# A change to a kernel

A Trainium2 kernel in Tile for eight cores. Each change is traced through the code before it is run; then its result is given, and at the end why.

## The inputs

From the reference program:

~~~python
kernel_name = 'mk_seq_preln_d1_jaxref_r8_8ba3ef'
~~~

The reference program's inputs, by name, type and shape, before any split over the cores:

~~~text
L0_attn_x: bfloat16 [4, 1024, 128]
L0_attn_Wq: bfloat16 [128, 128]
L0_attn_bq: bfloat16 [128]
L0_attn_Wk: bfloat16 [128, 128]
L0_attn_bk: bfloat16 [128]
L0_attn_Wv: bfloat16 [128, 128]
L0_attn_bv: bfloat16 [128]
L0_attn_Wo: bfloat16 [128, 128]
L0_attn_bo: bfloat16 [128]
L0_ffn_Wg: bfloat16 [128, 8]
L0_ffn_Ws1: bfloat16 [128, 256]
L0_ffn_Ws3: bfloat16 [128, 256]
L0_ffn_Ws2: bfloat16 [256, 128]
L0_ffn_We1: bfloat16 [8, 128, 256]
L0_ffn_We3: bfloat16 [8, 128, 256]
L0_ffn_We2: bfloat16 [8, 256, 128]
~~~

## The kernel

This version passes the check below.

~~~python
from contextlib import ExitStack
import ml_dtypes
import numpy as np
from concourse import bass, mybir
BF = mybir.dt.bfloat16
FH = mybir.dt.float16
F32 = mybir.dt.float32
ACT = mybir.ActivationFunctionType
ALU = mybir.AluOpType
ENG = mybir.EngineType
EPS = 1e-5
H, NS = 16, 4
MASKED = -60000.0
SCALE = 1.0 / float(np.sqrt(8.0))
def input_shard_spec():
    return {"L0_attn_x": (("core_a", "core_b"), None, None)}
def kernel(tc, ins, outs):
    nc = tc.nc
    out = outs[0]
    x = ins["L0_attn_x"]
    par = nc.gpsimd.partition_id() & 1
    par_pe = {}
    k = np.arange(128)[:, None]
    i = np.arange(64)[None, :]
    masks = np.stack([np.where(k <= 2 * i + p, 0.0, MASKED) for p in range(2)], 0).astype(np.float16)
    mask_d = nc.inline_tensor(masks, name="causal_masks")
    hm = np.zeros((128, H, 128), np.float16)
    for h in range(H):
        hm[8 * h : 8 * h + 8, h, :] = 1.0
    hm_d = nc.inline_tensor(hm, name="head_masks")
    eyes = np.stack([np.eye(128, dtype=ml_dtypes.bfloat16).view(np.float16), np.eye(128, dtype=np.float16)], 1)
    id_d = nc.inline_tensor(eyes, name="idents_bf_fh")
    sel = np.zeros((128, 8, 128), np.float16)
    for e in range(8):
        sel[e, e, :] = 1.0
    sel_d = nc.inline_tensor(sel, name="expert_sel")
    with ExitStack() as st:
        cp = st.enter_context(tc.sbuf_pool(name="const", bufs=1))
        wk = st.enter_context(tc.sbuf_pool(name="work", bufs=2))
        pp = st.enter_context(tc.sbuf_pool(name="probs", bufs=8))
        sm = st.enter_context(tc.sbuf_pool(name="small", bufs=4))
        psS = st.enter_context(tc.psum_pool(name="psS", bufs=3))
        psA = st.enter_context(tc.psum_pool(name="psA", bufs=1))
        tl = st.enter_context(tc.sbuf_pool(name="tail", bufs=8))
        x4 = st.enter_context(tc.sbuf_pool(name="x2", bufs=NS))
        x_sb = cp.tile([128, 8, 128], BF, name="x_sb")
        xv = x[0].rearrange("(s p) d -> p s d", p=128)
        idents = cp.tile([128, 2, 128], FH, name="idents")
        ident, idh = idents[:, 0, :].bitcast(BF), idents[:, 1, :]
        wraw = cp.tile([128, 4, 128], BF, name="wraw")
        bqk = cp.tile([128, 2], BF, name="bqk")
        hmask = cp.tile([128, H, 128], FH, name="hmask")
        bvo = cp.tile([128, 2, 128], BF, name="bvo")
        cmask = cp.tile([128, 64], FH, name="cmask")
        xq = cp.tile([128, NS, 128], BF, name="xq")
        wg = cp.tile([128, 8], BF, name="wg")
        esel = cp.tile([128, 8, 128], FH, name="esel")
        wgtw = [cp.tile([128, 128], FH, name=f"wgtw{j}") for j in range(NS)]
        w1 = cp.tile([128, 9, 256], BF, name="w1")
        w3 = cp.tile([128, 9, 256], BF, name="w3")
        w2 = cp.tile([128, 9, 2, 128], BF, name="w2")
        def attn_in(nm):
            return ins["L0_attn_" + nm]
        def ffn_in(nm):
            return ins["L0_ffn_" + nm]
        nc.sync.dma_start(out=x_sb[:, 0:2, :], in_=xv[:, 0:2, :])
        nc.scalar.dma_start(out=idents[:], in_=id_d[:, :, :])
        nc.sync.dma_start(out=wraw[:, 0, :], in_=attn_in("Wq")[:, :])
        nc.scalar.dma_start(out=wraw[:, 1, :], in_=attn_in("Wk")[:, :])
        nc.sync.dma_start(out=hmask[:, 0:8, :], in_=hm_d[:, 0:8, :])
        nc.sync.dma_start(out=bqk[:, 0:1], in_=attn_in("bq")[:, None])
        nc.sync.dma_start(out=bqk[:, 1:2], in_=attn_in("bk")[:, None])
        nc.gpsimd.dma_start(out=cmask[:], in_=mask_d[bass.ds(par, 1), :, :].rearrange("o k i -> (o k) i"))
        nc.sync.dma_start(out=x_sb[:, 2:4, :], in_=xv[:, 2:4, :])
        nc.sync.dma_start(out=wraw[:, 2, :], in_=attn_in("Wv")[:, :])
        nc.sync.dma_start(out=bvo[:, 0, :], in_=attn_in("bv")[None, :].to_broadcast([128, 128]))
        nc.sync.dma_start(out=hmask[:, 8:16, :], in_=hm_d[:, 8:16, :])
        nc.sync.dma_start(out=x_sb[:, 4:8, :], in_=xv[:, 4:8, :])
        nc.sync.dma_start(out=wraw[:, 3, :], in_=attn_in("Wo")[:, :])
        nc.sync.dma_start(out=bvo[:, 1, :], in_=attn_in("bo")[None, :].to_broadcast([128, 128]))
        nc.gpsimd.dma_start(
            out=xq[:], in_=x[0].rearrange("(j p t) d -> p j t d", p=128, t=2)[:, :, bass.ds(par, 1), :].rearrange("p j t d -> p j (t d)")
        )
        nc.sync.dma_start(out=wg[:], in_=ffn_in("Wg")[:, :])
        nc.sync.dma_start(out=esel[:], in_=sel_d[:, :, :])
        nc.sync.dma_start(out=w1[:, 8, :], in_=ffn_in("Ws1")[:, :])
        nc.sync.dma_start(out=w3[:, 8, :], in_=ffn_in("Ws3")[:, :])
        nc.sync.dma_start(out=w2[:, 8], in_=ffn_in("Ws2").rearrange("(c f) d -> f c d", f=128))
        nc.sync.dma_start(out=w1[:, 0:8, :], in_=ffn_in("We1").rearrange("e d f -> d e f"))
        nc.sync.dma_start(out=w3[:, 0:8, :], in_=ffn_in("We3").rearrange("e d f -> d e f"))
        for c in range(2):
            nc.sync.dma_start(out=w2[:, 0:8, c, :], in_=ffn_in("We2").rearrange("e (c f) d -> c f e d", f=128)[c])
        nhalf = cp.tile([128, 8], F32, name="nhalf")
        vaug = cp.tile([128, 8, H, 9], BF, name="vaug")
        bqkf = cp.tile([128, 2], F32, name="bqkf")
        idf = cp.tile([128, 128], F32, name="idf")
        wT = cp.tile([128, 3, 128], BF, name="wT")
        woT = cp.tile([128, 128], F32, name="woT")
        epst = cp.tile([128, 1], F32, name="epst")
        xn = cp.tile([128, 8, 128], FH, name="xn")
        xT = cp.tile([128, 8, 128], FH, name="xT")
        kT = cp.tile([128, 8, 128], FH, name="kT")
        qm = [cp.tile([128, H, 128], FH, name=f"qm{j}") for j in range(NS)]
        mv = cp.tile([128, 8, 2], F32, name="mv")
        rstd = cp.tile([128, 8], F32, name="rstd")
        xb = cp.tile([128, NS, 128], F32, name="xb")
        osb = [cp.tile([128, 128], BF, name=f"osb{j}") for j in range(NS)]
        every = [cp.tile([128, 8, 128], BF, name=f"every{j}") for j in range(NS)]
        xTq = xT[:].rearrange("p s t -> p (s t)").rearrange("p (j i t) -> p j i t", j=NS, t=2)
        sched = tc.manual_schedule(engines={ENG.PE, ENG.Activation, ENG.DVE, ENG.Pool})
        st.enter_context(sched)
        qs = {}
        def bn(src, mvt):
            stt = sm.tile([128, 6], F32, name="bnst")
            nc.vector.bn_stats(stt[:], src)
            nc.vector.bn_aggr(mvt, stt[:])
        def p_stats(j):
            stt = sm.tile([128, 2, 6], F32, name="bnst2")
            for n in range(2):
                nc.vector.bn_stats(stt[:, n, :], x_sb[:, 2 * j + n, :])
            for n in range(2):
                nc.vector.bn_aggr(mv[:, 2 * j + n, :], stt[:, n, :])
        def p_rstd_pool(j):
            sl = slice(2 * j, 2 * j + 2)
            ve = sm.tile([128, 2], F32, name="ve")
            nc.vector.tensor_scalar_add(ve[:], mv[:, sl, 1], EPS)
            nc.gpsimd.tensor_tensor(rstd[:, sl], ve[:], nhalf[:, 0:2], ALU.pow)
        def p_xn(j, eng):
            for s in (2 * j, 2 * j + 1):
                eng.tensor_scalar(xn[:, s, :], x_sb[:, s, :], mv[:, s, 0:1], rstd[:, s : s + 1], ALU.subtract, ALU.mult)
        def p_xT_mm(j):
            pt = psS.tile([128, 2, 128], FH, tag="S", name="pt")
            for s in (2 * j, 2 * j + 1):
                nc.tensor.transpose(pt[:, s - 2 * j, :], xn[:, s, :], idh)
            return pt
        def p_xT_cp(j, pt):
            nc.vector.tensor_copy(xT[:, 2 * j : 2 * j + 2, :], pt[:])
        def p_qk_mm(j):
            pk = psS.tile([128, 512], F32, tag="S", name="pk")
            nc.tensor.matmul(pk[:, 0:128], wT[:, 0, :], xTq[:, j, :, bass.ds(par_pe[0], 1)], start=True, stop=True)
            nc.tensor.matmul(pk[:, 256:512], wT[:, 1, :], xT[:, 2 * j : 2 * j + 2, :], start=True, stop=True)
            return pk
        def p_qk_cp(j, pk):
            q = wk.tile([128, 128], FH, name="q")
            qs[j] = q
            nc.vector.tensor_scalar_add(q[:], pk[:, 0:128], bqkf[:, 0:1])
            kp = pk[:, 256:512].rearrange("p (s t) -> p s t", s=2)
            kt = kT[:, 2 * j : 2 * j + 2, :]
            if j < 2:
                nc.scalar.activation(kt, kp, ACT.Identity, bias=bqkf[:, 1:2])
            else:
                nc.vector.tensor_scalar_add(kt, kp, bqkf[:, 1:2])
        def p_qm(j, eng, h0, n):
            eng.tensor_tensor(qm[j][:, h0 : h0 + n, :], qs[j][:].unsqueeze(1).to_broadcast([128, n, 128]), hmask[:, h0 : h0 + n, :], ALU.mult)
        def p_v_mm(j):
            pv_ = psS.tile([128, 2, 128], F32, tag="S", name="pvp")
            for s in (2 * j, 2 * j + 1):
                nc.tensor.matmul(pv_[:, s - 2 * j, :], xT[:, s, :], wT[:, 2, :], start=True, stop=True)
            return pv_
        def p_v_cp(j, pv_):
            for s in (2 * j, 2 * j + 1):
                nc.vector.tensor_tensor(
                    vaug[:, s, :, 0:8],
                    pv_[:, s - 2 * j, :].rearrange("p (h d) -> p h d", h=H),
                    bvo[:, 0, :].rearrange("p (h d) -> p h d", h=H),
                    ALU.add,
                )
        def p_wT_mm(n):
            pw = psS.tile([128, 128], BF, tag="S", name="pw")
            nc.tensor.transpose(pw[:], wraw[:, n, :], ident)
            return pw
        def p_wT_cp(n, pw):
            nc.vector.tensor_copy(woT[:] if n == 3 else wT[:, n, :], pw[:])
        units = []
        for j in range(NS):
            order = [2 * j, 2 * j + 1] + list(range(2 * j))
            for kb in order:
                if kb == 2 * j + 1:
                    units.append((j, kb, list(range(16)), 64))
                else:
                    units.append((j, kb, list(range(8)), 0))
                    units.append((j, kb, list(range(8, 16)), 0))
        n_u = len(units)
        s_tiles, p_tiles, pv_t = {}, {}, {}
        last_of = {j: max(u for u in range(n_u) if units[u][0] == j) for j in range(NS)}
        pv_left = {j: sum(len(un[2]) for un in units if un[0] == j) for j in range(NS)}
        pv_first = {j: True for j in range(NS)}
        def e_qk(u):
            j, kb, heads, c0 = units[u]
            n = len(heads)
            s = psS.tile([128, 1024], F32, tag="S", name="S")
            s_tiles[u] = s
            for g in range(2):
                hs = heads[g * n // 2 : (g + 1) * n // 2]
                m = kb >= 2 * j
                nc.tensor.matmul(
                    s[:, 512 * g : 512 * (g + 1)], kT[:, kb, :], qm[j][:, hs[0] : hs[-1] + 1, c0:128], start=True, stop=not m
                )
                if m:
                    sv = s[:, 512 * g : 512 * (g + 1)].rearrange("p (h q) -> p h q", h=n // 2)[:, :, 0:64]
                    nc.tensor.matmul(sv, idh, cmask[:].unsqueeze(1).to_broadcast([128, n // 2, 64]), start=False, stop=True)
        def e_exp(u):
            j, kb, heads, c0 = units[u]
            n, w = len(heads), 128 - c0
            p = pp.tile([128, n, w], BF, tag="P", name="P")
            p_tiles[u] = p
            nc.scalar.activation(p[:], s_tiles.pop(u)[:].rearrange("p (h q) -> p h q", h=n), ACT.Exp, scale=SCALE)
        def e_pv(u):
            j, kb, heads, c0 = units[u]
            if j not in pv_t:
                pv_t[j] = psA.tile([128, H, 9], F32, tag="pv", name="pv")
            p = p_tiles.pop(u)
            for a, h in enumerate(heads):
                pv_left[j] -= 1
                nc.tensor.matmul(
                    pv_t[j][c0:128, h, :], p[:, a, :], vaug[:, kb, h, :], start=pv_first[j], stop=pv_left[j] == 0, skip_group_check=True
                )
                pv_first[j] = False
        x1s, x2Ts, ys = {}, {}, {}
        def misc(shape, dt, name):
            return psA.tile(shape, dt, tag="misc", name=name)
        attn = {}
        def normalise(j):
            pv = pv_t[j]
            rl = sm.tile([128, H], F32, name="rl")
            a = wk.tile([128, H, 8], F32, name="a")
            attn[j] = a
            return [
                lambda: nc.vector.reciprocal(rl[:], pv[:, :, 8]),
                lambda: nc.vector.tensor_tensor(a[:], pv[:, :, 0:8], rl[:].unsqueeze(2).to_broadcast([128, H, 8]), ALU.mult),
            ]
        def g_post(j):
            a = attn[j]
            yield []
            pt = misc([128, 128], F32, "pat")
            nc.tensor.transpose(pt[:], a[:].rearrange("p h d -> p (h d)"), idf[:])
            yield None
            aT = wk.tile([128, 128], F32, name="aT")
            yield [lambda: nc.vector.tensor_copy(aT[:], pt[:])]
            po = misc([128, 128], F32, "po")
            nc.tensor.matmul(po[:], aT[:], woT[:], start=True, stop=True)
            yield None
            x1 = tl.tile([128, 128], F32, tag="x1", name="x1")
            x1s[j] = x1
            mv2 = sm.tile([128, 2], F32, name="mv2")
            stt = sm.tile([128, 6], F32, name="bnst")
            ve = sm.tile([128, 1], F32, name="ve2")
            yield [
                lambda: nc.vector.tensor_tensor(x1[:], po[:], xb[:, j, :], ALU.add),
                lambda: nc.vector.bn_stats(stt[:], x1[:]),
                lambda: nc.vector.bn_aggr(mv2[:], stt[:]),
                lambda: nc.vector.tensor_scalar_add(ve[:], mv2[:, 1:2], EPS),
            ]
            r2 = sm.tile([128, 1], F32, name="r2")
            nc.gpsimd.tensor_tensor(r2[:], ve[:], nhalf[:, 0:1], ALU.pow)
            yield None
            xn2 = wk.tile([128, 128], FH, name="xn2")
            x2T = x4.tile([128, 9, 128], FH, tag="x2T", name="x2T")
            x2Ts[j] = x2T
            yield [lambda: nc.vector.tensor_scalar(xn2[:], x1[:], mv2[:, 0:1], r2[:], ALU.subtract, ALU.mult)]
            pt2 = misc([128, 128], FH, "pt2")
            nc.tensor.transpose(pt2[:], xn2[:], idh)
            yield None
            yield [lambda: nc.vector.tensor_copy(x2T[:, 8, :], pt2[:])]
            pg = misc([128, 8], F32, "pg")
            pgs[j] = pg
            nc.tensor.matmul(pg[:], x2T[:, 8, :], wg[:], start=True, stop=True)
            yield None
        pgs, ths = {}, {}
        def e_gate(j):
            ths[j] = sm.tile([128, 8], F32, name="th")
            nc.scalar.activation(ths[j][:], pgs.pop(j)[:], ACT.Tanh, scale=0.5)
        def topk(th, j):
            g = sm.tile([128, 8], F32, name="g")
            m8 = sm.tile([128, 8], F32, name="m8")
            den = sm.tile([128, 1], F32, name="den")
            rest = sm.tile([128, 8], F32, name="rest")
            rden = sm.tile([128, 1], F32, name="rden")
            seln = sm.tile([128, 8], F32, name="seln")
            wgt = wgtw[j][:, 0:8]
            return wgt, [
                lambda: nc.vector.tensor_scalar(g[:], th[:], 0.5, 0.5, ALU.mult, ALU.add),
                lambda: nc.vector.max(m8[:], g[:]),
                lambda: nc.vector.memset(m8[:, 2:8], -1.0),
                lambda: nc.vector.tensor_tensor(den[:], m8[:, 0:1], m8[:, 1:2], ALU.add),
                lambda: nc.vector.match_replace(rest[:], m8[:], g[:], 0.0),
                lambda: nc.vector.reciprocal(rden[:], den[:]),
                lambda: nc.vector.tensor_tensor(seln[:], g[:], rest[:], ALU.subtract),
                lambda: nc.vector.tensor_scalar(wgt, seln[:], rden[:], None, ALU.mult),
            ]
        def g_route(j):
            yield []
            yield None
            yield []
            yield None
            wgt, ops = topk(ths[j], j)
            yield ops[:4]
            yield None
            yield ops[4:]
            pwt = misc([128, 128], FH, "pwt")
            nc.tensor.transpose(pwt[:], wgtw[j][:], idh)
            yield None
            wgT = sm.tile([128, 128], FH, name="wgT")
            yield [lambda: nc.vector.tensor_copy(wgT[:], pwt[:])]
            x2T = x2Ts[j]
            for c in range(2):
                pb = misc([128, 4, 128], F32, "pb")
                for e in range(4):
                    nc.tensor.matmul(pb[:, e, :], esel[:, 4 * c + e, :], wgT[:], start=True, stop=True)
                yield None
                yield [
                    lambda pb=pb, c=c: nc.vector.tensor_tensor(
                        x2T[:, 4 * c : 4 * c + 4, :], pb[:], x2T[:, 8, :].unsqueeze(1).to_broadcast([128, 4, 128]), ALU.mult
                    )
                ]
            yield None
        def mm_h(o, j, e):
            for f in range(2):
                nc.tensor.matmul(o[:, f, :], w1[:, e, 128 * f : 128 * f + 128], x2Ts[j][:, 8, :], start=True, stop=True)
        def mm_g(o, j, e):
            for f in range(2):
                nc.tensor.matmul(o[:, f, :], w3[:, e, 128 * f : 128 * f + 128], x2Ts[j][:, e, :], start=True, stop=True)
        def mm_y(j, b, e, first, last):
            for f in range(2):
                nc.tensor.matmul(ys[j][:], b[:, f, :], w2[:, e, f, :], start=first and f == 0, stop=last and f == 1)
        prods = {}
        def wide_h(s, j, es):
            for n, e in enumerate(es):
                mm_h(s[:, n], j, e)
        def wide_g(s, j, es):
            for n, e in enumerate(es):
                mm_g(s[:, n], j, e)
        def wide_silu(h, es):
            a = tl.tile([128, len(es), 2, 128], BF, tag="tsilu", name="tsilu")
            nc.scalar.activation(a[:], h[:, 0 : len(es)], ACT.Silu)
            return a
        def wide_prod(a, g, j, es, k):
            b = tl.tile([128, len(es), 2, 128], BF, tag="tprod", name="tprod")
            nc.vector.scalar_tensor_tensor(b[:], a[:], k, g[:, 0 : len(es)], ALU.mult, ALU.mult)
            for n, e in enumerate(es):
                prods[j, e] = b[:, n]
        JOBS = ((8,), (0, 1), (2, 3), (4, 5), (6, 7))
        def phase2():
            jobs = [(j, es) for j in range(NS) for es in JOBS]
            posts.append(g_slot_post(NS - 1))
            def e_y(j, es):
                if es == JOBS[0]:
                    ys[j] = psA.tile([128, 128], F32, tag="pv", name="y")
                for e in es:
                    mm_y(j, prods[j, e], e, e == 8, e == 7)
                if es == JOBS[-1]:
                    nc.vector.scalar_tensor_tensor(osb[j][:], ys[j][:], 1.0 / 3.0, x1s[j][:], ALU.mult, ALU.add)
                    send(j)
            for op in normalise(NS - 1):
                op()
            prev = None
            for n, (j, es) in enumerate(jobs):
                s = psS.tile([128, 2, 2, 2, 128], F32, tag="S", name="hgw")
                h, g = s[:, 0], s[:, 1]
                if state["posts"] == "pe" and posts:
                    resume(posts)
                    state["posts"] = "dve"
                for i in list(pgs):
                    e_gate(i)
                wide_h(h, j, es)
                wide_g(g, j, es)
                a = wide_silu(h, es)
                if n >= 2:
                    e_y(*jobs[n - 2])
                if posts:
                    for op in resume(posts) or ():
                        op()
                    state["posts"] = "pe"
                if prev:
                    wide_prod(*prev)
                prev = (a, g, j, es, 1.0)
            assert not posts
            wide_prod(*prev)
            for n in (2, 1):
                e_y(*jobs[-n])
        ov = out.rearrange("b (j p t) d -> j p b t d", j=NS, t=2)
        def send(j):
            inc = cc.remote_dma_broadcast_einops(every[j][:], osb[j][:], remote_sem=cc.sems[j], repeat="R p f -> S p R f")
            cc.wait_inc(cc.sems[j], inc, acquire=[every[j][:]])
            nc.sync.dma_start(out=ov[j], in_=every[j][:].rearrange("p (b t) d -> p b t d", t=2))
        cc = st.enter_context(tc.collective(replica_groups=[list(range(8))], shared_outs=[e[:] for e in every], sems=NS))
        warm = cp.tile([128, 512], FH, name="warm")
        nc.vector.memset(warm[:], 0.0)
        nc.vector.memset(epst[:], EPS)
        nc.gpsimd.memset(nhalf[:], -0.5)
        nc.gpsimd.memset(vaug[:, :, :, 8:9], 1.0)
        nc.gpsimd.tensor_copy(idf[:], ident)
        for j in range(NS):
            nc.gpsimd.memset(wgtw[j][:], 0.0)
        wps = psA.tile([128, 512], F32, tag="misc", name="wps")
        def warm_up(n, w=512):
            for _ in range(n):
                nc.tensor.matmul(wps[:, 0:w], warm[:, 0:128], warm[:, 0:w], start=True, stop=True)
        warm_up(4)
        par_pe[0] = nc.tensor.partition_id() & 1
        warm_up(1)
        p_stats(0)
        sd = sm.tile([128, 2], F32, name="sd")
        nc.scalar.activation(sd[:], mv[:, 0:2, 1], ACT.Sqrt, bias=epst[:])
        nc.vector.reciprocal(rstd[:, 0:2], sd[:])
        pw = psS.tile([128, 2, 128], BF, tag="S", name="pwqk")
        for n in range(2):
            nc.tensor.transpose(pw[:, n, :], wraw[:, n, :], ident)
            warm_up(3, 128)
        nc.scalar.copy(wT[:, 0:2, :], pw[:])
        nc.scalar.preload_act_table(ACT.Exp)
        p_xn(0, nc.vector)
        pt = p_xT_mm(0)
        warm_up(4, 128)
        p_xT_cp(0, pt)
        p_stats(1)
        p_rstd_pool(1)
        nc.vector.tensor_copy(bqkf[:], bqk[:])
        pk = p_qk_mm(0)
        warm_up(4)
        p_qk_cp(0, pk)
        p_qm(0, nc.vector, 0, 4)
        p_qm(0, nc.vector, 4, 4)
        e_qk(0)
        p_xn(1, nc.vector)
        pt = p_xT_mm(1)
        p_qm(0, nc.vector, 8, 8)
        e_qk(1)
        p_xT_cp(1, pt)
        pk = p_qk_mm(1)
        e_exp(0)
        e_exp(1)
        p_qk_cp(1, pk)
        e_qk(2)
        pw = p_wT_mm(2)
        p_qm(1, nc.vector, 0, 4)
        p_qm(1, nc.vector, 4, 4)
        p_wT_cp(2, pw)
        pvp = p_v_mm(0)
        p_qm(1, nc.vector, 8, 8)
        p_stats(2)
        p_rstd_pool(2)
        p_v_cp(0, pvp)
        p_xn(2, nc.vector)
        def g_prologue():
            yield []
            pt2 = p_xT_mm(2)
            pw = p_wT_mm(3)
            yield None
            nc.gpsimd.tensor_tensor(xb[:], xq[:], bvo[:, 1, :].unsqueeze(1).to_broadcast([128, NS, 128]), ALU.add)
            yield [lambda: p_xT_cp(2, pt2), lambda: p_wT_cp(3, pw)]
            pk2 = p_qk_mm(2)
            pvp1 = p_v_mm(1)
            yield None
            yield [lambda: p_qk_cp(2, pk2), lambda: p_v_cp(1, pvp1)]
            p_qm(2, nc.gpsimd, 0, 4)
            p_qm(2, nc.gpsimd, 4, 4)
            p_qm(2, nc.gpsimd, 8, 4)
            p_qm(2, nc.gpsimd, 12, 4)
            pvp2 = p_v_mm(2)
            yield None
            yield [lambda: p_v_cp(2, pvp2), lambda: p_stats(3)]
            p_rstd_pool(3)
            yield None
            yield [lambda: p_xn(3, nc.vector)]
            pt3 = p_xT_mm(3)
            yield None
            yield [lambda: p_xT_cp(3, pt3)]
            pk3 = p_qk_mm(3)
            yield None
            yield [lambda: p_qk_cp(3, pk3)]
            p_qm(3, nc.gpsimd, 0, 4)
            pvp3 = p_v_mm(3)
            yield None
            yield [lambda: p_v_cp(3, pvp3)]
            for g in range(4, H, 4):
                p_qm(3, nc.gpsimd, g, 4)
                yield None
                yield []
            yield None
        def g_slot_post(j):
            yield from g_post(j)
            yield from g_route(j)
        def resume(queue):
            while queue:
                r = next(queue[0], "end")
                if r != "end":
                    return r
                queue.pop(0)
            return None
        def weave(streams):
            streams = [list(x) for x in streams if x]
            while streams:
                for x in streams:
                    x.pop(0)()
                streams = [x for x in streams if x]
        pros, posts = [g_prologue()], []
        pend_pv, fin = [], []
        state = {"pros": "dve", "posts": "dve"}
        def pe_phase(name, queue):
            if state[name] == "pe" and queue:
                resume(queue)
                state[name] = "dve"
                return []
            if queue:
                r = resume(queue)
                if queue:
                    state[name] = "pe"
                return r or []
            return []
        for u in range(n_u):
            if u > 1:
                e_exp(u)
            for j in list(pgs):
                e_gate(j)
            if 3 <= u + 2 < n_u:
                e_qk(u + 2)
            streams = [normalise(j) for j in fin]
            posts.extend(g_slot_post(j) for j in fin)
            fin = []
            post_ops = pe_phase("posts", posts)
            if state["posts"] == "dve" and posts:
                post_ops = pe_phase("posts", posts)
            weave([pe_phase("pros", pros)])
            weave([[f for x in streams for f in x]])
            weave([post_ops])
            fresh = any(w >= 0 and units[w][0] != units[u][0] for w in (u - 1, u - 2))
            pend_pv.append((u + (3 if fresh else 2 if u < 8 else 1), u))
            for dl, v in sorted(pend_pv):
                if dl <= u:
                    e_pv(v)
                    pend_pv.remove((dl, v))
                    if pv_left[units[v][0]] == 0 and units[v][0] < NS - 1:
                        fin.append(units[v][0])
        nc.scalar.preload_act_table_set("silu_and_others")
        for dl, v in sorted(pend_pv):
            e_pv(v)
        phase2()
~~~

## The check

Each version is built for the chip and then run in the instruction-level simulator with its race detector on. The run must end, and the outputs must be finite and agree with the reference within bounds. A version can fail by a data race, a semaphore race, a deadlock, NaN or inf, wrong values, a read of memory that it has not written, or a refusal by the build. The simulator fills memory that was never written with NaN and refuses most reads of bytes that still belong to an earlier tile. Tile gives a tile its slot at its first write; tiles of one tag take their slots in the order in which the code first writes them, while other ready work may be reordered; a deadlock over slots is found when the kernel is built.

## Change 1, to the kernel above

~~~diff
--- before.py
+++ after.py
@@ -67,9 +67,9 @@
         nc.scalar.dma_start(out=idents[:], in_=id_d[:, :, :])
         nc.sync.dma_start(out=wraw[:, 0, :], in_=attn_in("Wq")[:, :])
         nc.scalar.dma_start(out=wraw[:, 1, :], in_=attn_in("Wk")[:, :])
-        nc.sync.dma_start(out=hmask[:, 0:8, :], in_=hm_d[:, 0:8, :])
         nc.sync.dma_start(out=bqk[:, 0:1], in_=attn_in("bq")[:, None])
         nc.sync.dma_start(out=bqk[:, 1:2], in_=attn_in("bk")[:, None])
+        nc.sync.dma_start(out=hmask[:, 0:8, :], in_=hm_d[:, 0:8, :])
         nc.gpsimd.dma_start(out=cmask[:], in_=mask_d[bass.ds(par, 1), :, :].rearrange("o k i -> (o k) i"))
         nc.sync.dma_start(out=x_sb[:, 2:4, :], in_=xv[:, 2:4, :])
         nc.sync.dma_start(out=wraw[:, 2, :], in_=attn_in("Wv")[:, :])
@@ -114,12 +114,17 @@
             stt = sm.tile([128, 6], F32, name="bnst")
             nc.vector.bn_stats(stt[:], src)
             nc.vector.bn_aggr(mvt, stt[:])
+        sts = {}
+        def p_stats1(j):
+            sts[j] = sm.tile([128, 2, 6], F32, name="bnst2")
+            for n in range(2):
+                nc.vector.bn_stats(sts[j][:, n, :], x_sb[:, 2 * j + n, :])
+        def p_stats2(j):
+            for n in range(2):
+                nc.vector.bn_aggr(mv[:, 2 * j + n, :], sts[j][:, n, :])
         def p_stats(j):
-            stt = sm.tile([128, 2, 6], F32, name="bnst2")
-            for n in range(2):
-                nc.vector.bn_stats(stt[:, n, :], x_sb[:, 2 * j + n, :])
-            for n in range(2):
-                nc.vector.bn_aggr(mv[:, 2 * j + n, :], stt[:, n, :])
+            p_stats1(j)
+            p_stats2(j)
         def p_rstd_pool(j):
             sl = slice(2 * j, 2 * j + 2)
             ve = sm.tile([128, 2], F32, name="ve")
@@ -128,15 +133,17 @@
         def p_xn(j, eng):
             for s in (2 * j, 2 * j + 1):
                 eng.tensor_scalar(xn[:, s, :], x_sb[:, s, :], mv[:, s, 0:1], rstd[:, s : s + 1], ALU.subtract, ALU.mult)
-        def p_xT_mm(j):
-            pt = psS.tile([128, 2, 128], FH, tag="S", name="pt")
+        def p_slot():
+            return psS.tile([128, 2, 512], F32, tag="S", name="pro")
+        def p_xT_mm(j, slot=None):
+            pt = (slot or p_slot())[:, 0, 0:128].bitcast(FH).rearrange("p (s t) -> p s t", s=2)
             for s in (2 * j, 2 * j + 1):
                 nc.tensor.transpose(pt[:, s - 2 * j, :], xn[:, s, :], idh)
             return pt
         def p_xT_cp(j, pt):
-            nc.vector.tensor_copy(xT[:, 2 * j : 2 * j + 2, :], pt[:])
-        def p_qk_mm(j):
-            pk = psS.tile([128, 512], F32, tag="S", name="pk")
+            nc.vector.tensor_copy(xT[:, 2 * j : 2 * j + 2, :], pt)
+        def p_qk_mm(j, slot=None):
+            pk = (slot or p_slot())[:, 0, :]
             nc.tensor.matmul(pk[:, 0:128], wT[:, 0, :], xTq[:, j, :, bass.ds(par_pe[0], 1)], start=True, stop=True)
             nc.tensor.matmul(pk[:, 256:512], wT[:, 1, :], xT[:, 2 * j : 2 * j + 2, :], start=True, stop=True)
             return pk
@@ -152,8 +159,8 @@
                 nc.vector.tensor_scalar_add(kt, kp, bqkf[:, 1:2])
         def p_qm(j, eng, h0, n):
             eng.tensor_tensor(qm[j][:, h0 : h0 + n, :], qs[j][:].unsqueeze(1).to_broadcast([128, n, 128]), hmask[:, h0 : h0 + n, :], ALU.mult)
-        def p_v_mm(j):
-            pv_ = psS.tile([128, 2, 128], F32, tag="S", name="pvp")
+        def p_v_mm(j, slot=None):
+            pv_ = (slot or p_slot())[:, 1, 0:256].rearrange("p (s t) -> p s t", s=2)
             for s in (2 * j, 2 * j + 1):
                 nc.tensor.matmul(pv_[:, s - 2 * j, :], xT[:, s, :], wT[:, 2, :], start=True, stop=True)
             return pv_
@@ -365,18 +372,18 @@
                 wide_h(h, j, es)
                 wide_g(g, j, es)
                 a = wide_silu(h, es)
-                if n >= 2:
-                    e_y(*jobs[n - 2])
+                if n >= 3:
+                    e_y(*jobs[n - 3])
+                if prev:
+                    wide_prod(*prev)
+                prev = (a, g, j, es, 1.0)
                 if posts:
                     for op in resume(posts) or ():
                         op()
                     state["posts"] = "pe"
-                if prev:
-                    wide_prod(*prev)
-                prev = (a, g, j, es, 1.0)
             assert not posts
             wide_prod(*prev)
-            for n in (2, 1):
+            for n in (3, 2, 1):
                 e_y(*jobs[-n])
         ov = out.rearrange("b (j p t) d -> j p b t d", j=NS, t=2)
         def send(j):
@@ -388,10 +395,9 @@
         nc.vector.memset(warm[:], 0.0)
         nc.vector.memset(epst[:], EPS)
         nc.gpsimd.memset(nhalf[:], -0.5)
-        nc.gpsimd.memset(vaug[:, :, :, 8:9], 1.0)
-        nc.gpsimd.tensor_copy(idf[:], ident)
         for j in range(NS):
-            nc.gpsimd.memset(wgtw[j][:], 0.0)
+            nc.vector.memset(wgtw[j][:], 0.0)
+        nc.gpsimd.tensor_copy(bqkf[:], bqk[:])
         wps = psA.tile([128, 512], F32, tag="misc", name="wps")
         def warm_up(n, w=512):
             for _ in range(n):
@@ -413,67 +419,70 @@
         pt = p_xT_mm(0)
         warm_up(4, 128)
         p_xT_cp(0, pt)
-        p_stats(1)
-        p_rstd_pool(1)
-        nc.vector.tensor_copy(bqkf[:], bqk[:])
+        p_stats1(1)
         pk = p_qk_mm(0)
         warm_up(4)
         p_qk_cp(0, pk)
+        p_stats2(1)
         p_qm(0, nc.vector, 0, 4)
         p_qm(0, nc.vector, 4, 4)
+        p_rstd_pool(1)
+        nc.gpsimd.memset(vaug[:, :, :, 8:9], 1.0)
+        nc.gpsimd.tensor_copy(idf[:], ident)
         e_qk(0)
+        p_qm(0, nc.vector, 8, 8)
+        e_qk(1)
         p_xn(1, nc.vector)
         pt = p_xT_mm(1)
-        p_qm(0, nc.vector, 8, 8)
-        e_qk(1)
+        e_qk(2)
         p_xT_cp(1, pt)
         pk = p_qk_mm(1)
+        pw = p_wT_mm(2)
         e_exp(0)
         e_exp(1)
         p_qk_cp(1, pk)
-        e_qk(2)
-        pw = p_wT_mm(2)
         p_qm(1, nc.vector, 0, 4)
         p_qm(1, nc.vector, 4, 4)
+        e_qk(3)
         p_wT_cp(2, pw)
+        p_qm(1, nc.vector, 8, 8)
         pvp = p_v_mm(0)
-        p_qm(1, nc.vector, 8, 8)
+        e_qk(4)
         p_stats(2)
         p_rstd_pool(2)
         p_v_cp(0, pvp)
         p_xn(2, nc.vector)
         def g_prologue():
             yield []
-            pt2 = p_xT_mm(2)
+            yield None
+            yield []
+            slot = p_slot()
+            pt2 = p_xT_mm(2, slot)
+            pvp1 = p_v_mm(1, slot)
+            yield None
+            nc.gpsimd.tensor_tensor(xb[:], xq[:], bvo[:, 1, :].unsqueeze(1).to_broadcast([128, NS, 128]), ALU.add)
+            yield [lambda: p_xT_cp(2, pt2), lambda: p_v_cp(1, pvp1)]
+            slot = p_slot()
+            pk2 = p_qk_mm(2, slot)
+            pvp2 = p_v_mm(2, slot)
+            yield None
+            yield [lambda: p_qk_cp(2, pk2)] + [lambda g=g: p_qm(2, nc.gpsimd, g, 4) for g in range(0, H, 4)] + [
+                lambda: p_v_cp(2, pvp2),
+                lambda: p_stats(3),
+                lambda: p_rstd_pool(3),
+            ]
             pw = p_wT_mm(3)
             yield None
-            nc.gpsimd.tensor_tensor(xb[:], xq[:], bvo[:, 1, :].unsqueeze(1).to_broadcast([128, NS, 128]), ALU.add)
-            yield [lambda: p_xT_cp(2, pt2), lambda: p_wT_cp(3, pw)]
-            pk2 = p_qk_mm(2)
-            pvp1 = p_v_mm(1)
-            yield None
-            yield [lambda: p_qk_cp(2, pk2), lambda: p_v_cp(1, pvp1)]
-            p_qm(2, nc.gpsimd, 0, 4)
-            p_qm(2, nc.gpsimd, 4, 4)
-            p_qm(2, nc.gpsimd, 8, 4)
-            p_qm(2, nc.gpsimd, 12, 4)
-            pvp2 = p_v_mm(2)
-            yield None
-            yield [lambda: p_v_cp(2, pvp2), lambda: p_stats(3)]
-            p_rstd_pool(3)
-            yield None
-            yield [lambda: p_xn(3, nc.vector)]
+            yield [lambda: p_wT_cp(3, pw), lambda: p_xn(3, nc.vector)]
             pt3 = p_xT_mm(3)
             yield None
             yield [lambda: p_xT_cp(3, pt3)]
-            pk3 = p_qk_mm(3)
-            yield None
-            yield [lambda: p_qk_cp(3, pk3)]
-            p_qm(3, nc.gpsimd, 0, 4)
-            pvp3 = p_v_mm(3)
-            yield None
-            yield [lambda: p_v_cp(3, pvp3)]
-            for g in range(4, H, 4):
+            slot = p_slot()
+            pk3 = p_qk_mm(3, slot)
+            pvp3 = p_v_mm(3, slot)
+            yield None
+            yield [lambda: p_qk_cp(3, pk3), lambda: p_v_cp(3, pvp3)]
+            for g in range(0, H, 4):
                 p_qm(3, nc.gpsimd, g, 4)
                 yield None
                 yield []
@@ -513,7 +522,7 @@
                 e_exp(u)
             for j in list(pgs):
                 e_gate(j)
-            if 3 <= u + 2 < n_u:
+            if 5 <= u + 2 < n_u:
                 e_qk(u + 2)
             streams = [normalise(j) for j in fin]
             posts.extend(g_slot_post(j) for j in fin)
~~~

### Trace

1. The hunks, in order.
- The first `hmask` half loads after both `bqk` columns, on the same sync queue.
- `p_stats` splits into `p_stats1`/`p_stats2` with the dict `sts`, tag `bnst2`.
- `p_slot()` makes a `[128, 2, 512]` F32 tile in tag `S`. `p_xT_mm` and `p_qk_mm` use its bank 0, and `p_v_mm` uses bank 1, 1 KiB.
- `phase2` runs `e_y` three jobs late, and `wide_prod` comes before the post ops.
- The `wgtw` memsets move to Vector and the `bqkf` copy to GpSimd. The `vaug` ones column and `idf` are filled later.
- The start is reordered: `e_qk(2)`, `e_qk(3)` and `e_qk(4)` are issued before the loop.
- `g_prologue` is rebuilt. `p_wT_mm(3)` and `p_wT_cp(3)`, which fill `woT`, move later.
- The loop issues `e_qk(u + 2)` only from u = 3.

2. Space. A `p_slot` tile is 2·512·4 = 4096 B, two banks, the same as an `S` score tile of 1024 fp32. Three slots give 6 banks, and `pv` and `misc` add 2, so 8 of 8 as before.

3. View shapes. `[:, 0, 0:128]` is 512 B, which as FH is 256 elements, split `s=2`, `t=128`. `pk` is one full bank of 512 fp32, with outputs at 0:128 and 256:512. `pv_` is 256 fp32 in bank 1. Transposes and V products sharing a slot therefore lie in different banks. The Trainium skill's PSUM page confines what a `first_mm` clears to one bank, so neither disturbs the other.

4. Can the early `e_qk(2)` starve on slots? Tag order at the start is S0, S1, pro(1), S2, pro(qk1), pw2, S3, pro(v0), S4. S2 needs one of S0, S1 or pro(1) freed. `e_exp(0)` needs only S0, and `p_xT_cp(1, pt)` needs only pro(1), so a slot frees without any later TensorE work. pro(qk1) and pw2 take slots freed by that copy and by `e_exp(0)`/`e_exp(1)`. S3 takes the slot of pro(qk1) after `p_qk_cp(1, pk)`. pro(v0) takes the slot of pw2 after `p_wT_cp(2, pw)`. S4 takes the slot of pro(v0) after `p_v_cp(0, pvp)`, or S2's after `e_exp(2)`. No cycle appears.

5. Operands of the early scores. The units are 0 = (0, kb0, heads 0-7), 1 = (0, kb0, 8-15), 2 = (0, kb1, all), 3 and 4 = (1, kb2), 5 = (1, kb3), 6 and 7 = (1, kb0), 8 and 9 = (1, kb1), and unit 10 begins j = 2. Unit 2 reads all of `qm[0]`, after `p_qm(0, nc.vector, 8, 8)`. Unit 3 reads heads 0-7 of `qm[1]`, after both 4-head calls. Unit 4 follows `p_qm(1, nc.vector, 8, 8)`. Each has its writer earlier.

6. Moved fills. `bqkf` is copied on GpSimd before `p_qk_cp(0, pk)`, SBUF to SBUF, legal there. The `vaug` ones are written before the first `e_pv`, at u = 2. `idf` is written before any `g_post`. `nhalf` still precedes `p_rstd_pool(1)`.

7. Now the prologue generator by trip; `pe_phase` takes one yield per u. Calls in state "dve" fetch a list and set "pe"; calls in state "pe" run to a `yield None`.
- u=0: first `yield []`. u=1: `yield None`. u=2: second `yield []`.
- u=3: `p_xT_mm(2, slot)`, `p_v_mm(1, slot)`, None.
- u=4: `xb` on GpSimd, then `p_xT_cp(2)` and `p_v_cp(1)`.
- u=5: `p_qk_mm(2, slot)`, `p_v_mm(2, slot)`.
- u=6: `p_qk_cp(2)`, four `p_qm(2, ...)`, `p_v_cp(2)`, `p_stats(3)`, `p_rstd_pool(3)`.
- u=7: `pw = p_wT_mm(3)`, None.
- u=8: `p_wT_cp(3, pw)`, `p_xn(3)`.
Unit 10 is issued at u = 8, after the `qm[2]` writes of u = 6. `vaug` for kb 2 and 3 is written at u = 4, and its first reader `e_pv(3)` comes at 3 + 3 = 6. Both hold.

8. Who reads `woT`, and when? Its only writer is `p_wT_cp(3, pw)`, through `woT[:] if n == 3 else ...`. Its reader is `nc.tensor.matmul(po[:], aT[:], woT[:], start=True, stop=True)` in `g_post`. The posts must be timed the same way.

9. Post timing. For u = 2, `fresh` looks at units 1 and 0, both j = 0, so its deadline is 2 + 2 = 4. At u = 4 `e_pv(2)` brings `pv_left[0]` from 16 to 0 (8 + 8 + 16 = 32 in all), and 0 enters `fin`.
- u=5: `g_slot_post(0)` is queued; the first call takes `yield []` and sets "pe". The second call is skipped.
- u=6: the "pe" call issues the `pat` transpose and sets "dve". The `if state["posts"] == "dve" and posts` call takes the `aT` copy and sets "pe".
- u=7: the "pe" call issues the `po` matmul, reading `woT`.

10. Comparison at u = 7. `post_ops = pe_phase("posts", posts)` stands before `weave([pe_phase("pros", pros)])`. So the `po` matmul is traced at u = 7 even before `p_wT_mm(3)`, and the copy into `woT` comes only at u = 8. Can dependency tracking repair this? It orders accesses by the code's order: the read comes first, and the later copy is merely a write after a read. TensorE is also in the manual schedule, so its order is the written one. No memset or DMA touches `woT` before.

11. Check against the old prologue: its `p_wT_mm(3)` ran at u = 1 and `p_wT_cp(3, pw)` at u = 2, five trips before the `po` read. The two empty yields and the two moved stages consume that margin. `xb`, also read by the post at u = 7, was written at u = 4 and is safe.

12. Remaining places. In `phase2`, `e_y(*jobs[n - 3])` reads products stored by `wide_prod` in an earlier trip, and at most about four of the eight `tprod` buffers are in use. The final `(3, 2, 1)` covers the last three jobs. `ys` for the next j reuses `pv` after the previous `osb` op. No fault there.

13. The forecast is a certain fault on every schedule: the first output projection, for j = 0, reads all of `woT` before anything has written it. That should be reported as a read of never-written memory. The alternatives are the same read showing as NaN in `po`, or the build stumbling because `woT` has no slot before its first write; both are less likely as the first report.

Verdict before the run: it reads memory that it has not written, or goes out of bounds (chance of passing: 3 in 100).

### Result

The version read memory that it had not written, or went out of bounds.

~~~text
concourse.bass_interp.WorkerFailure: Worker process crashed during simulation: 1 (exit code 1), 2 (exit code 1), 3 (exit code 1), 4 (exit code 1), 5 (exit code 1), 6 (exit code 1), 7 (exit code 1), 8 (exit code 1)
Worker 1 raised RuntimeError: Attempt to read data for sbuf tensor woT_167 (id: 28) accessed memory that's uninitialized
(The other workers' errors are in this exception's `raised`, and on stderr.)
~~~

## Trying a fix

Steps 8 to 10 found this fault. The message's `woT_167` is `woT`: the `po` matmul at u = 7 is traced before `p_wT_cp(3, pw)` at u = 8. A repair needs that copy by u = 6; the transpose then joins u = 5.

~~~diff
--- before.py
+++ after.py
@@ -466,13 +466,14 @@
             pk2 = p_qk_mm(2, slot)
             pvp2 = p_v_mm(2, slot)
+            pw = p_wT_mm(3)
             yield None
             yield [lambda: p_qk_cp(2, pk2)] + [lambda g=g: p_qm(2, nc.gpsimd, g, 4) for g in range(0, H, 4)] + [
                 lambda: p_v_cp(2, pvp2),
+                lambda: p_wT_cp(3, pw),
                 lambda: p_stats(3),
                 lambda: p_rstd_pool(3),
             ]
-            pw = p_wT_mm(3)
-            yield None
-            yield [lambda: p_wT_cp(3, pw), lambda: p_xn(3, nc.vector)]
+            yield None
+            yield [lambda: p_xn(3, nc.vector)]
             pt3 = p_xT_mm(3)
             yield None
~~~

`woT` is written at u = 6, one trip before `po`. At u = 5 the transpose asks for a fourth `S` tile beside scores 6 and 7 and the prologue slot; `e_exp(6)` frees one without later TensorE work, so no cycle forms. All other yields keep their trips, and `qm[3]` is complete at u = 19, before unit 22. A fault hidden later, in `phase2`, is the remaining risk; a pass is likely. Chance of passing: 90 in 100.

The patched version passed the check.

The run confirms that moving the copy from u = 8 to u = 6 removes the unwritten read and that no further fault shows in the simulator; the patched version was not run on a chip. The patch cures the fault and gives up only the late place of the `Wo` pair: transpose and copy each come two trips earlier. By the code, the empty prologue trips u = 1 and u = 2 were another place for the pair; that was not run.

## Why change 1 failed

The rule that decides the case is that Tile takes dependencies from the order in which the code writes the accesses: a read written before its only writer leaves that writer a mere write after a read. The order comes from the code, and the rule on unwritten memory from the message and the check. Before the change, the same matmul was protected by the copy at u = 2. A chip would be harmed too (not run): the projection for j = 0 would use bytes that are not Wo.

The trace in hindsight. Steps 8 to 10 decided it, and their trips hold on recount.

Step 4 is false in "Tag order at the start is S0": `pwqk` and the `p_slot` tiles of `p_xT_mm(0)` and `p_qk_mm(0)` come first. Its slot argument still holds.

Step 5 is false in "Unit 2 reads all of `qm[0]`": with c0 = 64 it reads 16 heads, columns 64 to 127 only.

The result settles step 13's doubt between this report, NaN and a build refusal. The patched version, which keeps the early scores and the three-job delay, also supports steps 4 and 12 in the simulator.

To carry over. When a change moves stages or adds empty yields in a generator that is stepped beside another, count the trips of the writes that fill each buffer and of its first reader in the other generator, including which phase is called first within a trip.
